# A change to a kernel

A Trainium2 kernel in raw Bass. Each change is traced through the code before it is run; then its result is given, and at the end why.

## The inputs

From the reference program:

~~~python
kernel_name = 'mk_conv_preact_d4_conv_nchw128_r2_db41a7'
~~~

The reference program's inputs, by name, type and shape:

~~~text
x: float32 [8, 64, 64, 64]
L0_conv_weight: float32 [64, 64, 7]
L0_conv_bias: float32 [64]
L1_conv_w_offset: float32 [18, 64, 3, 3]
L1_conv_b_offset: float32 [18]
L1_conv_w_mask: float32 [9, 64, 3, 3]
L1_conv_b_mask: float32 [9]
L1_conv_weight: float32 [64, 64, 3, 3]
L2_conv_w1: float32 [64, 64]
L2_conv_b1: float32 [64]
L2_conv_w2: float32 [576, 64]
L2_conv_b2: float32 [576]
L3_conv_gamma: float32 [64]
L3_conv_beta: float32 [64]
L3_conv_w_lbp: float32 [64, 64, 3, 3]
L3_conv_w_1x1: float32 [64, 64, 1, 1]
L3_conv_b_1x1: float32 [64]
~~~

## The kernel

This version passes the check below. Parts that the changes do not touch are left out, as marked.

~~~python
from contextlib import ExitStack
import concourse.bass as bass
from concourse import mybir
F32 = mybir.dt.float32
I32 = mybir.dt.int32
ALU = mybir.AluOpType
ACT = mybir.ActivationFunctionType
BATCH, CH, H, W = 8, 64, 64, 64
PAIRS = BATCH // 2
PIX = H * W
CHUNK = 512
ROWS = CHUNK // W
CHUNKS = PIX // CHUNK
TAPS = 9
PITCH = W + 2
PADH = H + 2
TILE = 128
HEX = [(dq, dr) for dq in range(-1, 2) for dr in range(-1, 2) if abs(dq + dr) <= 1]
ORDER = (6, 7, 8, 3, 4, 5, 0, 1, 2)
PER = 2
STEPS = (H + 2) // PER
TOTAL = PAIRS * STEPS
GROUP = 4
GROUPS = H // GROUP
BLOCKS = GROUPS + 1
RING = 12
HALF = W // 2
VROWS = 8
VTAP = (VROWS + 1) * W
VROW3 = 3 * VTAP - W
PARTS = 4
PART = W // PARTS
WIN = 32
MARGIN = (WIN - PART) // 2
TPITCH = W + 2 * MARGIN
REACH2 = 9.0
REACH_X = 0.25
OFFP = 32
COLS = TAPS * 2 * PART
CROW = PARTS * TAPS * 2 * 3 * PART
TABROWS = PADH * TPITCH
EPS = 1e-5
ROUND = 12582912.0
DW_VECTOR = 5
NSTAT = 10
FIN_STEPS = 22
GX, RP, QN, C1, C2, E1, E2 = range(7)
def centre(s, r):
    return s * PER - 1 + r
def tap_range(s, r):
    y = centre(s, r)
    return 3 * max(0, 1 - y), 3 * min(2, H - y) + 3
def terms(s, r):
    y = centre(s, r)
    every = [(GX, 0, y), (RP, 1, y), (QN, 1, y - 3), (C1, 2, y - 1), (C2, 2, y - 2), (E1, 2, y + 1), (E2, 2, y + 2)]
    low, high = (0, -1, -1), (H - 1, H - 1, H)
    return [(buf, t, row) for buf, t, row in every if low[t] <= row <= high[t]]
def block_of(t, row):
    return (row + (t > 0)) // GROUP
def slot_of(q, t, row):
    at = row + (t > 0)
    return (q * BLOCKS + at // GROUP) % 3 * GROUP + at % GROUP
def last_step(q, j, tables):
    used = [s for s in range(STEPS) for r in range(PER) for _, t, row in terms(s, r)
            if t in tables and block_of(t, row) == j]
    return q * STEPS + max(used) if used else None
def before_block(q, j, tables):
    n = q * BLOCKS + j - 3
    return last_step(n // BLOCKS, n % BLOCKS, tables) if n >= 0 else None
def load_step(q, j):
    old = before_block(q, j, (0,))
    at = q * STEPS + 2 * j - 3
    return at if old is None else max(at, old + 1)
def diff_step(q, j):
    old = before_block(q, j, (1, 2))
    at = q * STEPS + 2 * j - 2
    return at if old is None else max(at, old + 1)
def every(s, first, pitch, count):
    at = s - first
    return at // pitch if at >= 0 and at % pitch == 0 and at // pitch < count else None
def spans(first, n):
    out = []
    while n:
        k = min(n, RING - first % RING)
        out.append((first % RING, k))
        first, n = first + k, n - k
    return out
S_NORM0, S_CONV0, S_X1, S_STAT1, S_NORM1, S_TURN = 5, 6, 7, 15, 17, 18
S_DW, DW_PITCH, DW_TAPS = 6, 3, ((0, 3), (3, 6), (6, 9))
S_LAST3 = 30
def hex_tap(row, col):
    return HEX.index((1 - row, 1 - col))
def build(nc, x_in, w0_in, b0_in, woff_in, boff_in, wd_in, w1_in, b1_in, w2_in, b2_in, gamma_in, beta_in,
          w3_in, w11_in, b11_in, ident_in, gmat_in, cmat_in, lane_in, xbase_in, ybase_in, out):
    with ExitStack() as ctx:
        def sb(name, shape, dt=F32):
            return ctx.enter_context(nc.sbuf_tensor(name, shape, dt))
        def bank(name, n=1):
            return ctx.enter_context(nc.psum_tensor(name, [128, n * CHUNK], F32))
        def sem(name):
            return ctx.enter_context(nc.semaphore(name))
        x = sb("x", [128, PAIRS, PIX])
        ring0 = sb("ring0", [128, 2, ROWS + 2, PITCH])
        ring1 = sb("ring1", [128, 2, ROWS + 2, PITCH])
        ring2 = sb("ring2", [128, 2, ROWS + 2, PITCH])
        S_AT, T_AT = 0, 15 * TAPS * W
        CB_AT = T_AT + 3 * RING * 128
        VAL_AT = CB_AT + 3 * PER * COLS * 3
        ARENA = VAL_AT + 3 * VROW3
        arena = sb("arena", [128, ARENA])
        tstage = sb("tstage", [128, 4, 2, CH])
        offs = sb("offs", [128, 2, CHUNK])
        reach = sb("reach", [128, 2, CHUNK])
        far_max = sb("far_max", [128, 1])
        far_any = sb("far_any", [128, 1])
# ... lines 116 to 118 left out
        xbase = sb("xbase", [128, W])
        w0 = sb("w0", [128, len(HEX), 128])
        woff = sb("woff", [128, TAPS, 3 * OFFP])
        wd = sb("wd", [128, TAPS, CH])
        w1 = sb("w1", [128, 128])
        w2 = sb("w2", [128, TAPS, 128])
# ... lines 125 to 153 left out
        fone = sb("fone", [128, 4], I32)
        fgath = sb("fgath", [128, 4, CH])
        fsum = sb("fsum", [128, CH])
        fturn = sb("fturn", [128, W])
        vbank = bank("vbank", 4)
        cv, ein, small = bank("cv"), bank("ein", 2), bank("small")
        xtab = [nc.dram_tensor(f"xtab{i}", [2 * TABROWS, CH], F32, kind="Internal") for i in range(2)]
        crd = [nc.dram_tensor(f"crd{i}", [H * PARTS, TAPS, 2, 3, PART], F32, kind="Internal") for i in range(2)]
        rawm = [nc.dram_tensor(f"rawm{i}", [H, 2 * TAPS, W], F32, kind="Internal") for i in range(2)]
        fval = nc.dram_tensor("fval", [128, CH], F32, kind="Internal")
# ... lines 164 to 193 left out
        dist_made = sem("dist_made")
# ... lines 195 to 202 left out
        e2_made = sem("e2_made")
        dense_done = sem("dense_done")
# ... lines 205 to 236 left out
        tables = arena[:, T_AT:CB_AT].rearrange("p (t r c) -> p t r c", t=3, c=128)
        cbuf = arena[:, CB_AT:VAL_AT].rearrange("p (s r e) -> p s r e", s=3, r=PER)
        cview = arena[:, CB_AT:VAL_AT].rearrange("p (s k j x) -> p s k j x", s=3, j=3, x=PART)
        vlines = arena[:, VAL_AT:ARENA].rearrange("p (i u x) -> p i u x", i=3, x=W)
        def weight_buf(kind, n):
            return sbuf[:, n % 3 if kind == GX else 1 + 2 * kind + n % 2, :]
        def weight_of(kind, n):
            return weight_buf(kind, n).rearrange("p (k x) -> p k x", x=PART)
        def row_weight(kind, n, r):
            return weight_buf(kind, n)[:, r * COLS:(r + 1) * COLS].rearrange("p (k b x) -> p k b x", k=TAPS, b=2)
        def coord_of(j, n):
            return cview[:, n % 3, :, j, :]
        def ring_rows(ring, c, tap_y, tap_x):
            return ring[:, c % 2, tap_y:tap_y + ROWS, tap_x:tap_x + W]
        def x_chunk(q, c, n=CHUNK):
            return x[:, q, c * n:(c + 1) * n]
        def x_rows(q, c, n=CHUNK):
            return x_chunk(q, c, n).rearrange("p (a b) -> p a b", b=W)
        def x_lines(q, first, n):
            return x[:, q, first * W:(first + n) * W].rearrange("p (a b) -> p a b", b=W)
        x_dram = x_in.rearrange("(q b) c h w -> q (b c) (h w)", b=2)
# ... lines 258 to 263 left out
        SCRATCH = 2 * PADH * PITCH
        def rows_of(img, tap_y, tap_x, c, n=ROWS):
            v = img.rearrange("p (a b) -> p a b", b=PITCH)
            return v[:, c * n + tap_y:c * n + tap_y + n, tap_x:tap_x + W]
        SUMS = {0: 0, 1: 2, 2: 4, 3: 6}
        sum_bank = (cv, small, small, small)
        def gn_scale(k, q):
            return sm[:, k, 10:11] if k < 3 else mv3[:, 2, bass.ds(q, 1)]
        def gn_shift(k, q):
            return sm[:, k, 11:12] if k < 3 else mv3[:, 3, bass.ds(q, 1)]
        def scratch(i, n=CHUNK):
            return arena[:, SCRATCH + i * CHUNK:SCRATCH + i * CHUNK + n]
        def gbuf(c):
            return scratch(c % 2)
        def ybuf(c):
            return scratch(2 + c % 2)
        def midbuf(c):
            return scratch(4 + c % 2)
        def sdbuf(c):
            return scratch(6 + c % 2)
        MIXED = SCRATCH + 8 * CHUNK
        def mixed_rows(c):
            at = MIXED + c % 4 * 2 * ROWS * PITCH
            v = arena[:, at:at + 2 * ROWS * PITCH].rearrange("p (a b) -> p a b", b=PITCH)
            return v[:, 0:ROWS, :], v[:, ROWS:ROWS + ROWS // 2, :], v[:, ROWS + ROWS // 2:, :]
        W3MID = MIXED + 4 * 2 * ROWS * PITCH
        w3mid = arena[:, W3MID:W3MID + 6 * 128].rearrange("p (a b c) -> p a b c", a=2, b=3)
        DIAG = W3MID + 6 * 128
        assert DIAG + TAPS * TILE <= ARENA
        def diag(tap):
            return arena[:, DIAG + tap * TILE:DIAG + (tap + 1) * TILE]
# ... lines 295 to 300 left out
        def apart(eng, e):
            eng.sem_inc(passed[e], 1)
        block = ctx.enter_context(nc.Block())
        @block.sync
        def _(sp):
# ... lines 306 to 308 left out
            for dst, src in ((gmat, gmat_in), (ident, ident_in), (cmat, cmat_in), (lane, lane_in), (xbase, xbase_in),
                             (boff, boff_in)):
                sp.dma_start(dst[:, :], src).then_inc(consts, 16)
            sp.wait_ge(zeroed, 1)
            n = 0
            for half in range(2):
# ... lines 315 to 320 left out
                for dst, src in todo:
                    sp.dma_start(dst, src).then_inc(weights, 16)
                    n += 1
            assert n == NW
            sp.wait_ge(zeroed, 2)
            for t in xtab_rows:
                for dst in (t[0, :, :], t[PADH - 1, :, :]):
                    sp.dma_start(dst, tables[0:TPITCH, 1, 0, :]).then_inc(borders, 16)
                for dst in (t[1:H + 1, 0:MARGIN, :], t[1:H + 1, MARGIN + W:, :]):
                    sp.dma_start(dst.rearrange("y x e -> y (x e)"),
                                 tables[0:H, 1, 0:MARGIN, :].rearrange("p r c -> p (r c)")).then_inc(borders, 16)
            sp.wait_ge(weights, 16 * NW)
            for q in range(1, PAIRS):
                sp.dma_start(x[:, q, :], x_dram[q]).then_inc(x_rest, 16)
            def send_table(q, c):
                n = q * CHUNKS + c
                sp.wait_ge(tab_staged, n + 1)
                for r in range(2):
                    dst = xtab_rows[q % 2][c * ROWS + 1:(c + 1) * ROWS + 1, MARGIN:MARGIN + W, :]\
                        .rearrange("(t r) x e -> r x t e", r=2)[r]
                    sp.dma_start(dst, tstage[r * W:(r + 1) * W, :, :, :].rearrange("p t b c -> p t (b c)"))\
                      .then_inc(tab_sent, 16)
# ... lines 343 to 356 left out
            def load_rows(q, j):
# ... lines 358 to 365 left out
                for part in range(PARTS):
                    src = bass.AP(xtab[q % 2].ap().tensor, ((j * GROUP + 1) * TPITCH + part * PART) * 2 * CH,
                                  [[2 * CH, WIN], [TPITCH * 2 * CH, GROUP], [1, 2 * CH]])
                    sp.dma_start(tables[part * WIN:(part + 1) * WIN, 0, at:at + GROUP, :], src).then_inc(rows_in[n % 3], 16)
            def load_coords(n):
                q, s = n // STEPS, n % STEPS
# ... lines 372 to 376 left out
                for r in range(PER):
                    k0, k1 = tap_range(s, r)
                    first = (centre(s, r) - 1 + k0 // 3) * CROW + k0 * 6 * PART
                    for part in range(PARTS):
                        src = bass.AP(crd[q % 2].ap().tensor, first + part * (CROW // PARTS),
                                      [[0, WIN], [CROW + 18 * PART, (k1 - k0) // 3], [1, 18 * PART]])
                        dst = cbuf[part * WIN:(part + 1) * WIN, n % 3, r, k0 * 6 * PART:k1 * 6 * PART]
                        sp.dma_start(dst.rearrange("p (i e) -> p i e", e=18 * PART), src).then_inc(coords_in[n % 3], 16)
            for n in range(-STEPS, TOTAL):
                q, s = n // STEPS, n % STEPS
# ... lines 387 to 399 left out
            with sp.Fori(0, PAIRS) as q:
                for c in range(CHUNKS):
                    sp.wait_ge(out_done, q * CHUNKS + (c + 1))
                    sp.dma_start(out_dram[q, :, c * CHUNK:(c + 1) * CHUNK], x_chunk(q, c)).then_inc(stored, 16)
            sp.wait_ge(stored, 16 * PAIRS * CHUNKS)
        @block.gpsimd
        def _(pool):
# ... lines 407 to 409 left out
            pool.memset(cbuf[:, :, :, :], 0.0)
            pool.memset(tables[:, :, :, :], 0.0).then_inc(zeroed, 1)
            pool.wait_ge(zeroed, 2)
            slow_count = pool.alloc_register("slow_count")
            load_count = pool.alloc_register("load_count")
            pool.reg_mov(slow_count, 0)
            pool.reg_mov(load_count, 0)
            def settle(ins):
                ins.then_inc(slow_step, 1)
                pool.reg_add(slow_count, slow_count, 1)
                pool.wait_ge(slow_step, slow_count)
                apart(pool, "pool")
            def landed(part, n):
                pool.reg_add(load_count, load_count, 16 * n)
                pool.wait_ge(slow_in[part], load_count)
                apart(pool, "pool")
            def far_rows(q, g):
                part = q * 2 + g // (GROUPS // 2)
                coords, raw = crd[q % 2].ap(), rawm[q % 2].ap()
                P, F, G, L = fpos[:, :, :], fint[:, :, :], fgt[:, :, :], ffrac[:, :, :]
                with pool.Fori(0, GROUP) as r:
# ... lines 431 to 467 left out
                    with pool.Fori(0, 3) as i, pool.Fori(0, 3) as k:
# ... lines 469 to 479 left out
                        settle(pool.tensor_tensor(fsum[:, :], fgath[:, 0, :], fgath[:, 1, :], ALU.add))
                        pool.dma_start(fval.ap(), fsum[:, :]).then_inc(slow_in[part], 16)
                        landed(part, 1)
                        for b in range(2):
# ... lines 484 to 492 left out
            def far_group(q, g, flag):
                pool.wait_ge(val_moved, q * STEPS + 2 * g + 3)
                apart(pool, "pool")
                with pool.If(flag > 0):
                    far_rows(q, g)
                    pool.sem_inc(far_added, 1)
                with pool.Else():
                    pool.sem_inc(far_added, 1)
            def sub_rows(dst, src, q, j, done):
                at = (q * BLOCKS + j) % 3 * GROUP
                if j == 0:
# ... lines 504 to 515 left out
                for o, a, b, k in todo:
                    ins = pool.tensor_tensor(tables[:, dst, o:o + k, :], tables[:, src, a:a + k, :],
                                             tables[:, src, b:b + k, :], ALU.subtract)
                ins.then_inc(done, 1)
            def row_diffs(q, j):
                n = q * BLOCKS + j
                if j < GROUPS:
                    loads = sum(m % 3 == n % 3 and m % BLOCKS < GROUPS for m in range(n + 1))
                    pool.wait_ge(rows_in[n % 3], 16 * PARTS * loads)
                old = before_block(q, j, (1, 2))
                if old is not None:
                    pool.wait_ge(dense_done, old + 1)
                sub_rows(1, 0, q, j, diff_made)
            def row_bends(q, j):
                pool.wait_ge(diff_made, q * BLOCKS + j + 1)
                sub_rows(2, 1, q, j, tab_made)
            def wrap(q, c):
                n = q * CHUNKS + c
                pool.wait_ge(normed[0], n + 1)
                lines = ring0[:, n % 2, :, :]
                pool.tensor_copy(lines[:, :, 0:1], lines[:, :, W:W + 1])
                pool.tensor_copy(lines[:, :, W + 1:W + 2], lines[:, :, 1:2]).then_inc(wrapped, 1)
            def far_count(q, c):
                n = q * CHUNKS + c
                pool.wait_ge(crd_sent[n % 2], NSEND * (n // 2 + 1))
                some = far_row[0:1, q % 2, c, :]
                for i, (at, width) in enumerate(((TAPS, TAPS), (4, 4), (2, 2), (1, 1), (8, 1))):
                    pool.tensor_tensor(some[:, 0:width], some[:, 0:width], some[:, at:at + width], ALU.add)\
                        .then_inc(flag_made, 1)
                    pool.wait_ge(flag_made, 6 * n + i + 1)
                pool.tensor_copy(far_flag[0:1, q % 2, c:c + 1], some[:, 0:1]).then_inc(flag_made, 1)
                pool.wait_ge(flag_made, 6 * n + 6)
                apart(pool, "pool")
                return pool.value_load(far_flag[0:1, q % 2, c:c + 1])
# ... lines 550 to 570 left out
        def _(dve):
            v = nc.vector
            def stats_chunk(k, q, c):
                ins = v.bn_stats(bn[:, k, c, :], x_chunk(q, c))
                if c == CHUNKS - 1:
                    ins.then_inc(bn_done[k], 1)
            def stats_sum(k, q):
                dve.wait_ge(bn_done[k], q + 1)
                apart(dve, "dve")
                v.bn_aggr(sm[:, k, 0:2], bn[:, k, :, :].rearrange("p a b -> p (a b)"))\
                 .then_inc(stat_step[k], 1)
# ... lines 582 to 605 left out
            def sample_weights(n):
                dve.wait_ge(hat_made, n + 1)
                v.tensor_tensor(weight_of(GX, n), weight_of(GX, n), coord_of(2, n), ALU.mult).then_inc(gx_made, 1)
                dve.wait_ge(gx_made, n + 1)
                if n >= 2:
                    dve.wait_ge(dense_done, n - 1)
                dy, gx = coord_of(1, n), weight_of(GX, n)
                v.scalar_tensor_tensor(weight_of(RP, n), dy, 0.0, gx, ALU.max, ALU.mult).then_inc(rp_made, 1)
                v.scalar_tensor_tensor(weight_of(QN, n), dy, 0.0, gx, ALU.min, ALU.mult).then_inc(qn_made, 1)
                dve.wait_ge(qn_made, n + 1)
                v.scalar_tensor_tensor(weight_of(C1, n), gx, -1.0, weight_of(QN, n), ALU.mult, ALU.max)\
# ... lines 617 to 619 left out
                dve.wait_ge(over_made, n + 1)
                v.tensor_tensor(weight_of(E1, n), weight_of(E1, n), gx, ALU.mult).then_inc(e1_made, 1)
                v.tensor_tensor(weight_of(E2, n), weight_of(E2, n), gx, ALU.mult).then_inc(e2_made, 1)
            def x1_add(q, c):
                dve.wait_ge(conv0_done, q * CHUNKS + (c + 1))
                dve.wait_ge(normed[0], q * CHUNKS + min(c + 2, CHUNKS))
                v.scalar_tensor_tensor(x_chunk(q, c), cv[:, :], b0[:, 0:1], x_chunk(q, c),
                                       ALU.add, ALU.add).then_inc(x1_added, 1)
            def x1_stats(q, c):
                dve.wait_ge(x1_added, q * CHUNKS + (c + 1))
                apart(dve, "dve")
                stats_chunk(1, q, c)
            def offsets(q, c):
# ... lines 633 to 644 left out
                dve.wait_ge(off_step, 4 * n + 1)
                v.tensor_tensor(far, far, far_x, ALU.max).then_inc(off_step, 1)
                dve.wait_ge(off_step, 4 * n + 2)
                v.tensor_reduce(far_max[part, :], far, mybir.AxisListType.X, ALU.max).then_inc(off_step, 1)
                v.scalar_tensor_tensor(far, far, REACH2, m, ALU.is_lt, ALU.mult)
                dve.wait_ge(off_step, 4 * n + 3)
# ... lines 651 to 654 left out
            def x2_add(q, g):
                n = q * GROUPS + g
                dve.wait_ge(ein_done, n + 1)
                cols = GROUP * W
                part = x[:, q, g * cols:(g + 1) * cols].rearrange("p (y h x) -> p y h x", h=2, x=HALF)
                mixed = ein[:, :].rearrange("p (h e) -> p h e", h=2)[:, :, 0:cols // 2]\
                    .rearrange("p h (y x) -> p y h x", x=HALF)
                v.tensor_tensor(part, mixed, part, ALU.add).then_inc(x2_added, 1)
                if g % 2:
                    dve.wait_ge(x2_added, n + 1)
                    apart(dve, "dve")
                    stats_chunk(2, q, g // 2)
            def pool_mean(q):
                dve.wait_ge(stat_step[2], q * NSTAT + NSTAT)
                v.scalar_tensor_tensor(pooled[:, :], sm[:, 2, 0:1], gn_scale(2, q), gn_shift(2, q),
                                       ALU.mult, ALU.add).then_inc(pool_done, 1)
            def hidden(q):
                dve.wait_ge(hid_sum, q + 1)
                v.tensor_scalar(hid[:, :], small[:, 8:9], b1[:, 0:1], 0.0, ALU.add, ALU.max).then_inc(hid_done, 1)
            def kernels(q):
                dve.wait_ge(kern_sum, q + 1)
                v.tensor_tensor(kern[:, :], small[:, 16:16 + TAPS], b2[:, :], ALU.add).then_inc(kern_done, 1)
            def depthwise(q, c, taps):
                n = (q * CHUNKS + c) * TAPS
                if taps[0] == 0:
                    dve.wait_ge(kern_done, q + 1)
                    dve.wait_ge(normed[2], q * CHUNKS + min(c + 2, CHUNKS))
                for tap in range(*taps):
                    if tap:
                        dve.wait_ge(dw_done, n + tap)
                    v.scalar_tensor_tensor(x_rows(q, c), ring_rows(ring2, c, tap // 3, tap % 3),
                                           kern[:, tap:tap + 1], x_rows(q, c), ALU.mult, ALU.add).then_inc(dw_done, 1)
            LAST = (PAIRS - 1) * CHUNKS * TAPS
# ... lines 688 to 700 left out
            def stats_last(q):
                done = LAST + 2 * TAPS
                dve.wait_ge(dw_done, done)
                for c in range(DW_VECTOR):
                    stats_chunk(3, q, c)
                for c in range(DW_VECTOR, CHUNKS):
                    i = c - DW_VECTOR
                    dve.wait_ge(dw_sum, i + 1)
                    v.tensor_tensor(x_chunk(q, c), dw_bank[i], x_chunk(q, c), ALU.add).then_inc(dw_done, 1)
                for c in range(DW_VECTOR, CHUNKS):
                    dve.wait_ge(dw_done, done + c - DW_VECTOR + 1)
                    stats_chunk(3, q, c)
            def keep3(q):
                dve.wait_ge(stat_step[3], q * NSTAT + 1)
                v.tensor_copy(mv3[:, 0:2, q:q + 1].rearrange("p a b -> p (a b)"), sm[:, 3, 0:2])
            def edges():
                for img in (img_a3, img_b3):
                    v.memset(img[:, 0, :], 0.0)
                    v.memset(img[:, H + 1, :], 0.0)
                    v.memset(img[:, 1:H + 1, 0:1], 0.0)
                    last = v.memset(img[:, 1:H + 1, W + 1:W + 2], 0.0)
                last.then_inc(edge_zeroed, 1)
            def mix_weights3():
                g0, g1, g2 = (w3[:, 3 * i:3 * i + 3, :] for i in range(3))
                plus, minus = w3mid[:, 0, :, :], w3mid[:, 1, :, :]
                v.tensor_tensor(plus, g0, g2, ALU.add).then_inc(w3_step, 1)
                dve.wait_ge(w3_step, 1)
                v.tensor_tensor(minus, plus, g1, ALU.subtract)
                v.tensor_scalar(g2, g2, -1.0, None, ALU.mult).then_inc(w3_step, 1)
                dve.wait_ge(w3_step, 2)
                v.tensor_tensor(plus, plus, g1, ALU.add).then_inc(w3_step, 1)
                dve.wait_ge(w3_step, 3)
                v.tensor_scalar(w3mid[:, :, :, :], w3mid[:, :, :, :], 0.5, None, ALU.mult).then_inc(w3_step, 1)
# ... lines 734 to 830 left out
            count = [0]
            def step(ins, wait=True):
                count[0] += 1
                ins.then_inc(fin_step, 1)
                if wait:
                    dve.wait_ge(fin_step, count[0])
# ... lines 837 to 863 left out
            def mix_image(image, c):
                d = image[:, c * ROWS:c * ROWS + ROWS + 2, :]
                d12 = d[:, 1:1 + ROWS, :].rearrange("p (i r) b -> p i r b", r=2)
                d1, d2 = d12[:, :, 0, :], d12[:, :, 1, :]
                outer_rows, sum_rows, dif_rows = mixed_rows(c)
                v.tensor_tensor(sum_rows, d1, d2, ALU.add)
                v.tensor_tensor(dif_rows, d2, d1, ALU.subtract)
                return v.tensor_tensor(outer_rows, d[:, 0:ROWS, :], d[:, 2:2 + ROWS, :], ALU.subtract)
            def add_products(c, n):
                m2, m3 = (midbuf(c)[:, i * (CHUNK // 2):(i + 1) * (CHUNK // 2)].rearrange("p (i x) -> p i x", x=W)
                          for i in range(2))
                sd = sdbuf(c).rearrange("p (i r x) -> p i r x", r=2, x=W)
                dve.wait_ge(mid_moved, n)
                v.tensor_tensor(sd[:, :, 0, :], m2, m3, ALU.add)
                v.tensor_tensor(sd[:, :, 1, :], m2, m3, ALU.subtract).then_inc(mid_mixed, 1)
                dve.wait_ge(conv3_done, n)
                dve.wait_ge(mid_mixed, n)
                v.tensor_tensor(sd, outer[c % 2].rearrange("p (r i x) -> p i r x", r=2, x=W), sd, ALU.add)\
                 .then_inc(conv3_mixed, 1)
                dve.wait_ge(conv3_mixed, n)
            def mix_rows(q, half, c):
                dve.wait_ge(img3, q * CHUNKS + min(c + 2, CHUNKS))
                mix_image((img_a3, img_b3)[half], c).then_inc(rows_mixed, 1)
            def y_add(q, c):
                n = q * CHUNKS + (c + 1)
                add_products(c, n)
                dve.wait_ge(gn3_done, n)
                v.scalar_tensor_tensor(ybuf(c), sdbuf(c), 0.0, gbuf(c), ALU.max, ALU.add).then_inc(y_done, 1)
            def out_add(q, c):
                n = q * CHUNKS + (c + 1)
                dve.wait_ge(out_sum, n)
                v.scalar_tensor_tensor(x_chunk(q, c), last_bank[c % 2], b11[:, 0:1], x_chunk(q, c),
                                       ALU.add, ALU.add).then_inc(out_done, 1)
# ... lines 897 to 910 left out
        def _(act):
            a = nc.scalar
            act.wait_ge(zeroed, 1)
            for half in range(2):
                p = slice(half * CH, half * CH + CH)
                act.dma_start(w0[p, :, half * CH:(half + 1) * CH], w0_in).then_inc(first_weights, 16)
                act.dma_start(b0[p, :], b0_in).then_inc(first_weights, 16)
            def root(k, q):
                act.wait_ge(stat_step[k], q * NSTAT + 4)
                a.activation(sm[:, k, 6:7], sm[:, k, 5:6], ACT.Sqrt, bias=eps[:, 0:1]).then_inc(stat_sqrt[k], 1)
            def norm_lines(k, q, dst, first, n):
                return a.activation(dst[:, 1:W + 1] if n == 1 else dst[:, :, 1:W + 1],
                                    x[:, q, first * W:(first + 1) * W] if n == 1 else x_lines(q, first, n),
                                    ACT.Identity, bias=gn_shift(k, q), scale=gn_scale(k, q))
# ... lines 925 to 943 left out
            def norm_padded(k, q, c, ring):
                lines = ring[:, c % 2, :, :]
                top, bottom = c == 0, c == CHUNKS - 1
                if top:
                    a.activation(lines[:, 0, 1:W + 1], nothing, ACT.Copy)
                if bottom:
                    a.activation(lines[:, ROWS + 1, 1:W + 1], nothing, ACT.Copy)
                norm_lines(k, q, lines[:, top:ROWS + 2 - bottom, :], c * ROWS - 1 + top, ROWS + 2 - top - bottom)\
                    .then_inc(normed[k], 1)
            def norm1(q, c):
                n = q * CHUNKS + c
                if c == 0:
                    act.wait_ge(stat_step[1], (q + 1) * NSTAT)
                if n >= 2:
                    act.wait_ge(off_conv, n - 1)
                apart(act, "act")
                norm_padded(1, q, c, ring1)
            def norm2(q, c):
                n = q * CHUNKS + c
                if c == 0:
                    act.wait_ge(stat_step[2], (q + 1) * NSTAT)
                if n >= 2:
                    act.wait_ge(dw_done, (n - 1) * TAPS)
                apart(act, "act")
                norm_padded(2, q, c, ring2)
            def stage_table(q, c):
                n = q * CHUNKS + c
                act.wait_ge(tab_turned, n + 1)
                if n:
                    act.wait_ge(tab_sent, 32 * n)
                a.activation(tstage[:, :, :, :].rearrange("p t b c -> p (t b c)"), cv[:, :], ACT.Copy)\
                 .then_inc(tab_staged, 1)
            def move_offsets(q, c):
                n = q * CHUNKS + c
                act.wait_ge(off_conv, n + 1)
                if n >= 2:
                    act.wait_ge(crd_sent[n % 2], NSEND * (n // 2))
                both, last = slice(0, OFFP + 2 * TAPS), slice(2 * OFFP, 2 * OFFP + 2 * TAPS)
                a.activation(offs[both, n % 2, :], cv[both, :], ACT.Identity, bias=boff[both, 0:1])
                a.activation(offs[last, n % 2, :], cv[last, :], ACT.Sigmoid, bias=boff[last, 0:1])\
                 .then_inc(off_moved, 1)
            def move_val(n):
# ... lines 986 to 989 left out
                for r in range(PER):
# ... lines 991 to 993 left out
                    for part in (lines[:cut], lines[cut:]):
                        if part:
# ... lines 996 to 1000 left out
                            dst = bass.AP(dst.tensor, dst.offset + VAL_AT + i * VROW3 + line * W,
                                          [list(dst.ap[0]), [PART, PARTS], [VTAP, 3 * len(part)], [1, PART]])
                            ins = a.activation(dst, src, ACT.Copy)
                ins.then_inc(val_moved, 1)
            def distances(n):
                act.wait_ge(coords_in[n % 3], 16 * PARTS * PER * (n // 3 + 1))
                if n >= 3:
                    act.wait_ge(dense_done, n - 2)
                a.activation(weight_of(GX, n), coord_of(0, n), ACT.Abs, bias=lane[:, 0:1]).then_inc(dist_made, 1)
            def hat(n):
                act.wait_ge(dist_made, n + 1)
                a.activation(weight_of(GX, n), weight_of(GX, n), ACT.Relu, bias=lane[:, 1:2], scale=-1.0)\
                 .then_inc(hat_made, 1)
            def over(n):
                if n >= 2:
                    act.wait_ge(dense_done, n - 1)
                a.activation(weight_of(E1, n), coord_of(1, n), ACT.Relu, bias=lane[:, 2:3])
                a.activation(weight_of(E2, n), coord_of(1, n), ACT.Relu, bias=lane[:, 3:4]).then_inc(over_made, 1)
            def head(q, s):
                if s == 4:
                    root(0, q)
                c = every(s, S_NORM0, 1, CHUNKS)
                if c is not None:
                    norm0(q, c)
                if s == S_STAT1 + 1:
                    root(1, q)
                c = every(s, S_NORM1, 2, CHUNKS)
                if c is not None:
                    norm1(q, c)
                c = every(s, S_TURN + 1, 2, CHUNKS)
                if c is not None:
                    stage_table(q, c)
                c = every(s, S_TURN + 2, 2, CHUNKS)
                if c is not None:
                    move_offsets(q, c)
            def tail(q, s):
                if s == 2:
                    root(2, q)
                for c in range(2):
                    if s == 4 + c:
                        norm2(q, c)
                c = every(s, S_DW + len(DW_TAPS), DW_PITCH, CHUNKS - 2)
                if c is not None:
                    norm2(q, c + 2)
                if s == S_LAST3 + 1:
                    root(3, q)
            def last_tail(q):
                root(2, q)
                act.wait_ge(stat_step[2], (q + 1) * NSTAT)
                act.wait_ge(edge_zeroed, 1)
                for c in range(CHUNKS):
                    a.activation(rows_of(img_a, 1, 1, c), x_rows(q, c), ACT.Identity,
                                 bias=gn_shift(2, q), scale=gn_scale(2, q)).then_inc(normed[2], 1)
                act.wait_ge(kern_done, q + 1)
                for tap in range(TAPS):
                    ins = a.activation(diag(tap), ident[:, :], ACT.Copy, scale=kern[:, tap:tap + 1])
                ins.then_inc(diag_made, 1)
                root(3, q)
            act.wait_ge(padded, 1)
# ... lines 1060 to 1081 left out
            def fill(img, q, c):
                a.activation(rows_of(img, 1, 1, c), x_rows(q, c), ACT.Identity,
                             bias=fin[:, 1, bass.ds(q, 1)], scale=fin[:, 0, bass.ds(q, 1)]).then_inc(img3, 1)
            with act.Fori(0, PAIRS // 2) as h:
                for c in range(CHUNKS):
                    fill(img_a, h * 2, c)
                for half in range(2):
                    q = h * 2 + half
                    for c in range(CHUNKS):
# ... lines 1091 to 1094 left out
                        if half == 0:
                            fill(img_b, q + 1, c)
        @block.tensor
        def _(pe):
            t_ = nc.tensor
            def group_mean(k, q):
                pe.wait_ge(stat_step[k], q * NSTAT + 1)
                if k == 0 and q:
                    pe.wait_ge(off_moved, q * CHUNKS)
                t_.matmul(sum_bank[k][:, SUMS[k]:SUMS[k] + 2], gmat[:, :], sm[:, k, 0:2], start=True, stop=True)\
                  .then_inc(stat_sum[k], 1)
            def conv0(q, c):
                n = q * CHUNKS + c
                pe.wait_ge(wrapped, n + 1)
                if c:
                    pe.wait_ge(x1_added, n)
                elif q:
                    pe.wait_ge(off_moved, n)
                for i, (dq, dr) in enumerate(HEX):
                    ins = t_.matmul(cv[:, :], w0[:, i, :], ring_rows(ring0, c, 1 - dq, 1 - dr),
                                    start=(i == 0), stop=(i == len(HEX) - 1))
                ins.then_inc(conv0_done, 1)
            def turn_table(q, c):
                n = q * CHUNKS + c
                pe.wait_ge(normed[1], n + 1)
                if c:
                    pe.wait_ge(off_moved, n)
                else:
                    pe.wait_ge(x1_added, (q + 1) * CHUNKS)
                for i in range(ROWS):
                    ins = t_.matmul(cv[i % 2 * W:(i % 2 + 1) * W, i // 2 * TILE:(i // 2 + 1) * TILE],
                                    ring1[:, c % 2, i + 1, 1:W + 1], ident[:, :], start=True, stop=True)
                ins.then_inc(tab_turned, 1)
            def off_sum(q, c):
                n = q * CHUNKS + c
                pe.wait_ge(tab_staged, n + 1)
                for tap in range(TAPS):
                    ins = t_.matmul(cv[0:3 * OFFP, :], woff[:, tap, :], ring_rows(ring1, c, tap // 3, tap % 3),
                                    start=(tap == 0), stop=(tap == TAPS - 1))
                ins.then_inc(off_conv, 1)
            def dense(n):
                q, s = n // STEPS, n % STEPS
                made = {GX: gx_made, RP: rp_made, QN: qn_made, C1: c1_made, C2: c2_made, E1: e1_made, E2: e2_made}
                pe.wait_ge(tab_made, q * BLOCKS + max(block_of(t, row) for r in range(PER) for _, t, row in terms(s, r)) + 1)
                if n:
                    pe.wait_ge(val_moved, n)
                for r in range(PER):
                    k0, k1 = tap_range(s, r)
                    todo = terms(s, r)
                    for i, (kind, t, row) in enumerate(todo):
                        if r == 0:
                            pe.wait_ge(made[kind], n + 1)
                        for part in range(PARTS):
                            p = slice(part * WIN, (part + 1) * WIN)
                            for b in range(2):
                                side = (b + part // 2) % 2
                                first = part * CHUNK + (r * TAPS + k0) * PART
                                dst = vbank[side * CH:(side + 1) * CH, first:first + (k1 - k0) * PART]
                                ins = t_.matmul(dst.rearrange("p (k x) -> p k x", x=PART),
                                                tables[p, t, slot_of(q, t, row), b * CH:(b + 1) * CH],
                                                row_weight(kind, n, r)[p, k0:k1, b, :],
                                                start=(i == 0), stop=(i == len(todo) - 1),
                                                tile_position=(part * WIN, side * CH))
                    if r == 0:
                        for kind in sorted(made.keys() - {kind for kind, _, _ in todo}):
                            pe.wait_ge(made[kind], n + 1)
                ins.then_inc(dense_done, 1)
            def mix(q, g):
                n = q * GROUPS + g
                pe.wait_ge(far_added, n + 1)
                if n:
                    pe.wait_ge(x2_added, n)
                for k in range(TAPS):
                    first = k % 3 * (VROWS + 1) + g % 2 * GROUP
                    for h in range(2):
                        for side in range(2):
                            p, b = slice(side * CH, (side + 1) * CH), (side + h) % 2
                            dst = ein[b * CH:(b + 1) * CH, h * CHUNK:h * CHUNK + GROUP * HALF]
                            ins = t_.matmul(dst.rearrange("p (y x) -> p y x", x=HALF), wd[p, k, :],
                                            vlines[p, k // 3, first:first + GROUP, h * HALF:(h + 1) * HALF],
                                            start=(k == 0), stop=(k == TAPS - 1))
                ins.then_inc(ein_done, 1)
            def hidden(q):
                pe.wait_ge(pool_done, q + 1)
                t_.matmul(small[:, 8:9], w1[:, :], pooled[:, :], start=True, stop=True).then_inc(hid_sum, 1)
            def kernels(q):
                pe.wait_ge(hid_done, q + 1)
                for tap in range(TAPS):
                    ins = t_.matmul(small[:, 16 + tap:17 + tap], w2[:, tap, :], hid[:, :], start=True, stop=True)
                ins.then_inc(kern_sum, 1)
            def head(q, s):
                if s == 3:
                    group_mean(0, q)
                c = every(s, S_CONV0, 1, CHUNKS)
                if c is not None:
                    conv0(q, c)
                if s == S_STAT1:
                    group_mean(1, q)
                c = every(s, S_TURN, 2, CHUNKS)
                if c is not None:
                    turn_table(q, c)
                c = every(s, S_TURN + 1, 2, CHUNKS)
                if c is not None:
                    off_sum(q, c)
            def tail(q, s):
                if s == 2:
                    group_mean(2, q)
                if s == 3:
                    hidden(q)
                if s == 4:
                    kernels(q)
                if s == S_LAST3 + 1:
                    group_mean(3, q)
            def depthwise_last(q, c):
                pe.wait_ge(diag_made, 1)
                pe.wait_ge(normed[2], (q + 1) * CHUNKS)
                for tap in range(TAPS):
                    ins = t_.matmul(dw_bank[c - DW_VECTOR], diag(tap), rows_of(img_a, tap // 3, tap % 3, c),
                                    start=(tap == 0), stop=(tap == TAPS - 1))
                ins.then_inc(dw_sum, 1)
            def last_tail(q):
                group_mean(2, q)
                hidden(q)
                kernels(q)
                for c in range(DW_VECTOR, CHUNKS):
                    depthwise_last(q, c)
                group_mean(3, q)
            pe.wait_ge(consts, 16 * NCONST)
            for n in range(-STEPS, TOTAL + 2):
                q, s = n // STEPS, n % STEPS
                if n == -STEPS + S_CONV0:
                    pe.wait_ge(first_weights, 64)
                if n == -STEPS + S_TURN:
                    pe.wait_ge(weights, 16 * NW)
                if 0 <= n < TOTAL:
                    dense(n)
# ... lines 1231 to 1238 left out
            last_tail(PAIRS - 1)
            for n, src in ((0, fin[:, 2, 0:1]), (1, fin[:, 2, 1:2])):
                pe.wait_ge(fin_step, 6 + 5 * n)
                t_.matmul(small[:, 32 + 2 * n:33 + 2 * n], cmat[:, :], src, start=True, stop=True)\
                  .then_inc(fin_sum, 1)
            def half_width(c, plus, minus, upper, lower):
                outer_rows, sum_rows, dif_rows = mixed_rows(c)
                outer_rows = outer_rows.rearrange("p (i r) b -> p i r b", r=2)
                half_bank = (slice(0, CHUNK // 2), slice(CHUNK // 2, CHUNK))
                def product(dst, kernels, rows):
                    for i, (dx, weight) in enumerate(kernels):
                        ins = t_.matmul(dst, weight, rows[:, :, dx:dx + W], start=(i == 0), stop=(i == len(kernels) - 1))
                    return ins
                product(middle[c % 2][:, half_bank[0]], plus, sum_rows)
                product(middle[c % 2][:, half_bank[1]], minus, dif_rows).then_inc(mid_done, 1)
                product(outer[c % 2][:, half_bank[0]], upper, outer_rows[:, :, 0, :])
                product(outer[c % 2][:, half_bank[1]], lower, outer_rows[:, :, 1, :]).then_inc(conv3_done, 1)
            def out_mix(q, c):
                pe.wait_ge(y_done, q * CHUNKS + (c + 1))
                t_.matmul(last_bank[c % 2], w11[:, :], ybuf(c), start=True, stop=True).then_inc(out_sum, 1)
            def conv3(q, c):
                pe.wait_ge(rows_mixed, q * CHUNKS + (c + 1))
                cols = range(3)
                half_width(c, [(dx, w3mid[:, 0, dx, :]) for dx in cols], [(dx, w3mid[:, 1, dx, :]) for dx in cols],
                           [(dx, w3[:, dx, :]) for dx in cols], [(dx, w3[:, 6 + dx, :]) for dx in cols])
            pe.wait_ge(w3_step, 4)
            with pe.Fori(0, PAIRS // 2) as h:
                for half in range(2):
                    for c in range(CHUNKS):
                        conv3(h * 2 + half, c)
                        if c or half:
                            out_mix(h * 2 + (half if c else 0), (c - 1) % CHUNKS)
                out_mix(h * 2 + 1, CHUNKS - 1)
NW = 26
NSEND = 16 * 8
NCONST = 6
_INS = ["x", "w0", "b0", "woff", "boff", "wd", "w1", "b1", "w2", "b2", "gamma", "beta", "w3", "w11", "b11",
        "ident", "gmat", "cmat", "lane", "xbase", "ybase"]
def kernel(**inputs):
# ... lines 1278 to 1280 left out
    i = {k: np.asarray(v) for k, v in inputs.items()}
    col = lambda a: a.reshape(-1, 1)
    a = {"x": i["x"]}
    order = np.array(ORDER)
    a["w0"] = i["L0_conv_weight"].transpose(1, 2, 0)
    a["b0"] = col(i["L0_conv_bias"])
    wo = i["L1_conv_w_offset"].reshape(TAPS, 2, CH, TAPS)[order]
    wm = i["L1_conv_w_mask"].reshape(TAPS, CH, TAPS)[order]
    a["woff"] = np.stack([wo[:, 1], wo[:, 0], wm]).transpose(2, 3, 0, 1)
    bo = i["L1_conv_b_offset"].reshape(TAPS, 2)[order]
    boff = np.zeros((128, 1), np.float32)
    for j, part in enumerate((bo[:, 1], bo[:, 0], i["L1_conv_b_mask"][order])):
        for half in range(2):
            first = j * OFFP + half * TAPS
            boff[first:first + TAPS, 0] = part
    a["boff"] = boff
    a["wd"] = i["L1_conv_weight"].reshape(CH, CH, TAPS).transpose(1, 2, 0)[:, order]
    a["w1"] = i["L2_conv_w1"].transpose(1, 0)
    a["b1"] = col(i["L2_conv_b1"])
# ... lines 1300 to 1320 left out
    for name in _INS:
        arr = np.ascontiguousarray(a[name])
        arrays[f"in_{name}"] = arr
        args.append(nc.dram_tensor(f"in_{name}", arr.shape, mybir.dt.from_np(arr.dtype), kind="ExternalInput").ap())
    args.append(nc.dram_tensor("out_0", (BATCH, CH, H, W), F32, kind="ExternalOutput").ap())
# ... lines 1326 to 1329 left out
~~~

## The check

Each version is built for the chip and then run in the instruction-level simulator with its race detector on. The run must end, and the outputs must be finite and agree with the reference within bounds. A version can fail by a data race, a semaphore race, a deadlock, NaN or inf, wrong values, a read of memory that it has not written, or a refusal by the build. The simulator fills memory that was never written with NaN and refuses most reads of bytes that still belong to an earlier tile.

## Change 1, to the kernel above

~~~diff
--- before.py
+++ after.py
@@ -38,13 +38,15 @@
 OFFP = 32
 COLS = TAPS * 2 * PART
 CROW = PARTS * TAPS * 2 * 3 * PART
+PAIR_PITCH = (2 * PER + 1) * COLS
 TABROWS = PADH * TPITCH
 EPS = 1e-5
 ROUND = 12582912.0
 DW_VECTOR = 5
 NSTAT = 10
 FIN_STEPS = 22
-GX, RP, QN, C1, C2, E1, E2 = range(7)
+GX, RP, QN, C1, C2, E2, E1 = range(7)
+SHARED = ((C1, C2), (E2, E1))
 def centre(s, r):
     return s * PER - 1 + r
 def tap_range(s, r):
@@ -55,6 +57,16 @@
     every = [(GX, 0, y), (RP, 1, y), (QN, 1, y - 3), (C1, 2, y - 1), (C2, 2, y - 2), (E1, 2, y + 1), (E2, 2, y + 2)]
     low, high = (0, -1, -1), (H - 1, H - 1, H)
     return [(buf, t, row) for buf, t, row in every if low[t] <= row <= high[t]]
+def groups(s):
+    first, second = ([(kind, r, t, row) for kind, t, row in terms(s, r)] for r in range(PER))
+    if tap_range(s, 0) != tap_range(s, 1):
+        return [[term] for term in first + second]
+    pairs = [[a, b] for a in first for b in second if (a[0], b[0]) in SHARED]
+    assert all(a[2:] == b[2:] for a, b in pairs)
+    alone = [[term] for term in first + second if not any(term in pair for pair in pairs)]
+    alone.sort(key=lambda group: group[0][0])
+    kinds = lambda group: max(kind for kind, *_ in group)
+    return sorted(alone + pairs, key=kinds)
 def block_of(t, row):
     return (row + (t > 0)) // GROUP
 def slot_of(q, t, row):
@@ -1138,26 +1150,34 @@
                 pe.wait_ge(tab_made, q * BLOCKS + max(block_of(t, row) for r in range(PER) for _, t, row in terms(s, r)) + 1)
                 if n:
                     pe.wait_ge(val_moved, n)
-                for r in range(PER):
+                todo = groups(s)
+                waited = {kind for group in todo for kind, *_ in group}
+                for kind in sorted(made.keys() - waited):
+                    pe.wait_ge(made[kind], n + 1)
+                waited.clear()
+                for i, group in enumerate(todo):
+                    for kind, *_ in group:
+                        if kind not in waited:
+                            pe.wait_ge(made[kind], n + 1)
+                            waited.add(kind)
+                    kind, r, t, row = group[0]
                     k0, k1 = tap_range(s, r)
-                    todo = terms(s, r)
-                    for i, (kind, t, row) in enumerate(todo):
-                        if r == 0:
-                            pe.wait_ge(made[kind], n + 1)
-                        for part in range(PARTS):
-                            p = slice(part * WIN, (part + 1) * WIN)
-                            for b in range(2):
-                                side = (b + part // 2) % 2
-                                first = part * CHUNK + (r * TAPS + k0) * PART
-                                dst = vbank[side * CH:(side + 1) * CH, first:first + (k1 - k0) * PART]
-                                ins = t_.matmul(dst.rearrange("p (k x) -> p k x", x=PART),
-                                                tables[p, t, slot_of(q, t, row), b * CH:(b + 1) * CH],
-                                                row_weight(kind, n, r)[p, k0:k1, b, :],
-                                                start=(i == 0), stop=(i == len(todo) - 1),
-                                                tile_position=(part * WIN, side * CH))
-                    if r == 0:
-                        for kind in sorted(made.keys() - {kind for kind, _, _ in todo}):
-                            pe.wait_ge(made[kind], n + 1)
+                    rows = len(group)
+                    for part in range(PARTS):
+                        p = slice(part * WIN, (part + 1) * WIN)
+                        for b in range(2):
+                            side = (b + part // 2) % 2
+                            first = part * CHUNK + (r * TAPS + k0) * PART
+                            dst = vbank[side * CH:(side + 1) * CH, first:first + rows * (k1 - k0) * PART]
+                            src = row_weight(kind, n, r)[p, k0:k1, b, :]
+                            if rows == 2:
+                                src = bass.AP(src.tensor, src.offset, [list(src.ap[0]), [PAIR_PITCH, 2],
+                                                                       [2 * PART, k1 - k0], [1, PART]])
+                                dst = dst.rearrange("p (r k x) -> p r k x", r=2, x=PART)
+                            else:
+                                dst = dst.rearrange("p (k x) -> p k x", x=PART)
+                            ins = t_.matmul(dst, tables[p, t, slot_of(q, t, row), b * CH:(b + 1) * CH], src,
+                                            start=(i == 0), stop=(i == len(todo) - 1), tile_position=(part * WIN, side * CH))
                 ins.then_inc(dense_done, 1)
             def mix(q, g):
                 n = q * GROUPS + g
~~~

### Trace

1. The diff, hunk by hunk.
 - Constants: `PAIR_PITCH = (2 * PER + 1) * COLS` is new; `E2, E1` swap numbers to 5 and 6; `SHARED` names two kind pairs. This moves E1 and E2 slots in the weight part of the arena.
 - `groups(s)` is new and returns lists of (kind, r, t, row).
 - `dense(n)`: one loop over groups replaces the loop over r. It touches the vbank PSUM banks, the weight slots, `tables`, the seven `*_made` semaphores, the start and stop flags, and a hand-built moving operand. `dense_done` still rides on the last matmul.

2. Slots after the renumbering. `weight_buf` gives `n % 3` for GX and `1 + 2 * kind + n % 2` for the others. RP has 3,4; QN 5,6; C1 7,8; C2 9,10; E2 11,12; E1 13,14. The weight area is `15 * TAPS * W` = 8640 words. A slot must hold two rows of COLS = 9·2·16 = 288, so 576 words, and 15·576 = 8640. The highest slot, 14, fits. The printed writers use names: `weight_of(E1, n)` and `weight_of(E2, n)` in `over` and `sample_weights`. Lines 617 to 619 of `sample_weights` are left out and nothing is assumed about them. Writers and the PE agree on the new places through the same function.

3. Does the pitch reach the partner's row? PAIR_PITCH = 5·288 = 1440. From C1 row 0 (n even, slot 7, word 4032) it reaches 5472. C2 row 1 is 9·576 + 288 = 5472. From E2 row 0 with n odd, slot 12, word 6912 goes to 8352, and E1 row 1 is 14·576 + 288 = 8352; its end is 8640. Parity is equal on both sides. Both addresses match, and the swap of E1 and E2 is what makes the second pair's step positive.

4. Do paired terms share a stationary operand? With y for r=0, r=1 has y+1. C1 at r=0 uses table 2 row y-1; C2 at r=1 uses (y+1)-2 = y-1. E2 at r=0 uses y+2; E1 at r=1 uses (y+1)+1. The assert on `a[2:] == b[2:]` therefore holds, and `slot_of` gives one slot for both.

5. Which steps pair, by hand.
 - s=0: y=-1 and 0, ranges (6,9) and (3,9). They differ, so every term stands alone.
 - s=1: y=1, 2, both (0,9).
 - s=16: y=31, 32, both (0,9).
 - s=31: y=61, 62, both (0,9).
 - s=32: y=63, 64, ranges (0,6) and (0,3), alone.

 Could equal but partial ranges occur, which would break the contiguous destination? No: equal ranges are always (0,9), so `first:first + 2 * 9 * 16` spans 288 columns, exactly row 0's 144 and row 1's 144. The bank holds 512.

6. The operand. `src` before rewriting has its partition pair, offset with slot, row, partition and b, and steps 32 and 1. The new list is [partition], [1440,2], [32,9], [1,16]. Dim 0 steps one arena row over 32 partitions; every later step stays in the row and inside the arena, as the Trainium skill's SBUF page requires (partitions from dim 0 alone). Steps fit 16 bits, 288 columns are below 512, and the operand has four dims in all, the layout that page names. The output is contiguous, r·k·x = 2·9·16. Legal.

7. The start flag is the sharp question: only i==0 has start, yet row 1 no longer has its own. Trace s=16. The sort by greatest kind gives GX r0, GX r1, RP r0, RP r1, QN r0, QN r1, C1 r1, C2 r0, [C1 r0, C2 r1], E2 r1, E1 r0, [E2 r0, E1 r1]. GX r0 starts in each bank `part`, once for partitions 0-63 and once for 64-127. By the PSUM page, this clears the bits of the whole bank on the written quadrants, then sets columns 0-143. The two sides own different quadrants, so neither clears the other's. GX r1 without start meets clear bits in 144-287 and overwrites. All later groups find set bits and add. Stale sums of step n-1 cannot survive, because all columns' bits were cleared first.

8. The same question at the ends. s=0: r=0 has RP(-1), E1(0), E2(1); r=1 has GX, RP, C1, E1, E2. RP r0 starts, GX r1 overwrites columns of taps 3-8, and the rest add. s=32: r=0 is GX, RP, QN, C1, C2, E1; r=1 is QN, C1, C2. GX starts, QN r1 overwrites taps 0-2. In each row every term has the same tap range, so no column is added to before it is overwritten. Boundary pairs at s=1 and s=31: C2 row -1 meets low[2] = -1, and E2 row 64 at y=62 meets high[2] = 64, so both pairs exist.

9. Is there a row-tile conflict in one bank? `part * CHUNK` keeps each row tile in its own bank, and `tile_position=(part * WIN, side * CH)` is unchanged. The stop flag now falls only on the final group; the same page says it has no observable effect on hardware, and `move_val` reads only after `dense_done`, which rides on that group's last matmul, so it reads only after the group is stopped.

10. Waits. Every group waits each kind it first uses, both members of a pair included, before its matmuls. Unused kinds are waited first: QN and C2 at s=0, E2 at s=32. Does that early wait close a cycle? The printed producers of step n need `dense_done` at most n-1 (RP, E1 and E2 writers: `dense_wait` of n-1, meaning dense(n-2) done). None needs dense(n). No cycle. The name in the bracket should read the `dense_done, n - 1` wait. All seven waits still precede the instruction carrying `dense_done`, so writers released by it stay ordered.

11. For even n, the C1/C2 pair's span skips over the other parity's C1 slot and C2 row 0. Slot 8 may be written for n+1 while dense(n) reads 7 and 9. The elements named are disjoint, so the real access does not overlap; slot 7 is not rewritten until `dense_done` reaches n+1 for step n+2.

12. PSUM reuse: `pe.wait_ge(val_moved, n)` still precedes all writes, and matmuls complete in program order, so `dense_done` on the last one covers all. Part of `move_val` and `tail` is left out and untouched.

13. Weighing: the sum of terms is unchanged except for fp32 order, the operands are in range, and no wait is lost. The riskiest new access is the 1440-word paired read of C1/C2 and E2/E1; it is closed by `weight_buf`'s `1 + 2 * kind + n % 2` and the per-group waits. The single start is closed by whole-bank clearing. The forecast is a pass, with small doubt over the unprinted weight lines.

Verdict before the run: it passes the check (chance of passing: 88 in 100).

### Result

The version passed the check.

## Why change 1 passed

A near version failed with a data race:

~~~text
RaceCondition: Single-core race (core 0)
WRITE(arena) without proper synchronization with prior op READ(arena) which is DVE instruction #437, but this WRITE is only synchronized with DVE instructions through #436.
Prior Instruction I-26469 : DVE TensorTensor out=[dt.float32@arena_set+6336:[[23424, 128], [1, 576]]] in=[dt.float32@arena_set+6336:[[23424, 128], [1, 576]], dt.float32@arena_set+1152:[[23424, 128], [1, 576]]] op=AluOpType.mult  update:S[e2_made]++1
[cut]
~~~

From that version to this one:

~~~diff
--- before.py
+++ after.py
@@ -1152,5 +1152,8 @@
                     pe.wait_ge(val_moved, n)
                 todo = groups(s)
-                waited = set()
+                waited = {kind for group in todo for kind, *_ in group}
+                for kind in sorted(made.keys() - waited):
+                    pe.wait_ge(made[kind], n + 1)
+                waited.clear()
                 for i, group in enumerate(todo):
                     for kind, *_ in group:
@@ -1176,6 +1179,4 @@
                             ins = t_.matmul(dst, tables[p, t, slot_of(q, t, row), b * CH:(b + 1) * CH], src,
                                             start=(i == 0), stop=(i == len(todo) - 1), tile_position=(part * WIN, side * CH))
-                for kind in sorted(made.keys() - waited):
-                    pe.wait_ge(made[kind], n + 1)
                 ins.then_inc(dense_done, 1)
             def mix(q, g):
~~~

The easiest place to break was the wait for a kind that a step does not use. At s=32, y is 63 and 64, so E2 would need rows 65 and 66, above 64, and `terms` drops it. Yet `sample_weights` still multiplies E2 there, and `over` may refill that slot two steps later once `dense_done` allows it.

`ins.then_inc(dense_done, 1)` attaches to the last matmul. In the near version the loop over `made.keys() - waited` stood after that matmul in program order, so the increment did not depend on `e2_made`.

The message fits n=32. Offset 6336 is 11·576, the E2 slot for even n. Offset 1152 is 2·576, the GX slot for n % 3 = 2. The racing write is cut off. A printed write that fits it is `distances(35)`, which refills GX slot 2, a slot that the multiply only reads, and whose `act.wait_ge(dense_done, n - 2)` asks for 33, the count after dense(32); `over(34)`, which refills slot 11, asks for the same 33 with its `act.wait_ge(dense_done, n - 1)`. Both rely on `dense_done` to cover the E2 multiply.

This version puts `pe.wait_ge(made[kind], n + 1)` for unused kinds ahead of all matmuls, so `dense_done` again follows all seven waits. The original kernel had that protection too: its wait under `if r == 0:` came before the r=1 matmuls. The rule comes from the code, and the message confirms it.

The trace in hindsight. The forecast was right. Step 10 decided it: "All seven waits still precede the instruction carrying `dense_done`", with E2 at s=32 named among the early waits. That is the line the near version lacked.

Step 8 is false in its reason: "C2 row -1 meets low[2] = -1, and E2 row 64 at y=62 ... so both pairs exist". Those terms are not in the pairs. At s=1 the pair is C1 at y=1 and C2 at y=2, both row 0; at s=31 it is E2 at y=61 and E1 at y=62, both row 63. The pairs do exist.

Step 2 left the unprinted weight lines open; the pass settles them, and the single start flag, for the simulator only. A chip run: not run.

To carry over. When matmuls are regrouped and one completion semaphore stands for all producers of a step, check that the waits for producers whose data the step does not use come before the matmul carrying the increment, especially at the boundary steps where terms drop out.
